# A change to a kernel

A Trainium2 kernel in Tile for eight cores. Each change is traced through the code before it is run; then its result is given, and at the end why.

## The inputs

From the reference program:

~~~python
kernel_name = 'mk_prb_d1_jaxref_r4_faa65b'
~~~

The reference program's inputs, by name, type and shape, before any split over the cores:

~~~text
L0_attn_x: bfloat16 [16, 512, 256]
L0_attn_Wq: bfloat16 [512, 256]
L0_attn_Wkv_down: bfloat16 [64, 256]
L0_attn_Wk_up: bfloat16 [512, 64]
L0_attn_Wv_up: bfloat16 [512, 64]
L0_attn_Wo: bfloat16 [256, 512]
L0_ffn_w_gate: bfloat16 [704, 256]
L0_ffn_w_up: bfloat16 [704, 256]
L0_ffn_w_down: bfloat16 [256, 704]
~~~

## The kernel

This version passes the check below.

~~~python
import concourse.bass as bass
from concourse import mybir
from concourse.kernels.custom_comms.mesh import tile_mesh_allgather_device
from concourse.libnrt import PhysicalAddress, get_dma_mask_from_physical, logical_to_physical_core_id
F32 = mybir.dt.float32
F16 = mybir.dt.float16
BF = mybir.dt.bfloat16
I32 = mybir.dt.int32
U16 = mybir.dt.uint16
A = mybir.AluOpType
AF = mybir.ActivationFunctionType
X = mybir.AxisListType.X
ALL = ("core_a", "core_b", "hbm")
GROUPS = [list(range(8))]
NT = 8
NH = 16
P1 = 3
ET = mybir.EngineType
MANUAL = {ET.PE, ET.DVE, ET.Activation, ET.SP}
NORM_ON_ACT = range(8)
def input_shard_spec():
    return {
        "L0_attn_x": (ALL, None, None),
        "L0_ffn_w_gate": (("core_a", "core_b"), "hbm"),
        "L0_ffn_w_up": (("core_a", "core_b"), "hbm"),
        "L0_ffn_w_down": (ALL, None),
    }
def gather_on_rank0(tc, cc, recv, out, mine):
    for arm in tc.SwitchCoreId([mybir.EngineType.Pool]):
        me = arm.logical % 8
        phys = [logical_to_physical_core_id(arm.logical - me + r, arm.node_id_4, trn_type="TRN2") for r in range(8)]
        masks = [get_dma_mask_from_physical(p, phys[0]) for p in phys]
        to = PhysicalAddress.from_phys(phys[0])
        cc.remote_dma(out[:, me], mine, remote_sem=recv, pid=to.pnc, routing_id=to.rid, dma_engine_mask=masks[me])
        if me == 0:
            cc.wait_inc(recv, sum(m.bit_count() for m in masks), acquire=[out])
def v16(ap):
    return ap.rearrange("p (b j) -> p b j", j=16)
def ajb(ap):
    return ap.rearrange("p (a j b) -> p a j b", a=4, j=16)
def bc(ap):
    return ap.rearrange("p (a b) -> p a b", a=4)[:, :, None, :].to_broadcast([128, 4, 16, 11])
MAGIC = 1.5 * 2.0**22
S14 = 2.0**14
def fp4_round(nc, y):
    yu = y.bitcast(U16)
    nc.vector.tensor_scalar(yu, yu, 255, None, A.add)
    nc.vector.tensor_scalar(yu, yu, 0xFE00, None, A.bitwise_and)
def fp4_exponent(nc, y, e):
    nc.vector.tensor_scalar(e.bitcast(I32), y.bitcast(I32), 0x7F800000, None, A.bitwise_and)
    nc.vector.tensor_scalar(e, e, 1.0, MAGIC, A.max, A.mult)
def fp4_grid(nc, y, e, y3, out, scale_bc):
    nc.gpsimd.tensor_tensor(y, y, e, A.add)
    nc.gpsimd.tensor_tensor(y, y, e, A.subtract)
    return nc.gpsimd.tensor_tensor(out, y3, scale_bc, A.mult)
def kernel(tc, ins, outs):
    nc = tc.nc
    out = outs[0]
    x = ins["L0_attn_x"]
    with (
        tc.sbuf_pool(name="const", bufs=1) as cp,
        tc.sbuf_pool(name="work", bufs=2) as wp,
        tc.sbuf_pool(name="pexp", bufs=3) as ep,
        tc.psum_pool(name="psA", bufs=2) as pA,
        tc.psum_pool(name="psB", bufs=3) as pB,
        tc.psum_pool(name="psC", bufs=3) as pC,
        tc.manual_schedule(engines=MANUAL),
    ):
        due, clock = [], [0]
        def later(n, f, *a):
            due.append((clock[0] + n, f, a))
        def tick():
            now = [d for d in due if d[0] <= clock[0]]
            due[:] = [d for d in due if d[0] > clock[0]]
            for _, f, a in now:
                f(*a)
            clock[0] += 1
        warm = cp.tile([128, 512], BF, name="warm")
        nc.vector.memset(warm[:], 0.0)
        neg = cp.tile([1, 512], F16, name="neg")
        nc.vector.memset(neg[:], -1.0)
        LT = [cp.tile([128, 1024], F16, name=f"LT{i}") for i in range(2)]
        QA = [cp.tile([128, 8, 512], F16, name=f"QA{i}") for i in range(2)]
        LR = [slice(0, 64), slice(64, 128)]
        ZR = [slice(64, 128), slice(0, 64)]
        OR = [slice(64, 65), slice(0, 1)]
        wz = warm[:].bitcast(F16)
        for i, eng in enumerate((nc.vector, nc.gpsimd)):
            eng.memset(LT[i][ZR[i], :], 0.0)
            eng.memset(QA[i][ZR[i], 0:1, :], 0.0)
        def neg_rows():
            for i in range(2):
                nc.sync.dma_start(
                    out=LT[i][OR[i], :].rearrange("p (a n) -> p a n", a=2),
                    in_=neg[:, None, :].to_broadcast([1, 2, 512]),
                )
        def zero_qa(g, n):
            for i in range(2):
                nc.sync.dma_start(out=QA[i][ZR[i], g : g + n, :], in_=wz[ZR[i], None, :].to_broadcast([64, n, 512]))
        xb = cp.tile([128, NT, 256], BF, name="xb")
        xf = x[:, :, :].rearrange("b (t p) d -> p (b t) d", p=128)
        nc.sync.dma_start(out=xb[:, 0:2, :], in_=xf[:, 0:2, :])
        nc.scalar.dma_start(out=xb[:, 2:4, :], in_=xf[:, 2:4, :])
        wkv = cp.tile([64, 256], BF, name="wkv")
        nc.scalar.dma_start(out=wkv[:], in_=ins["L0_attn_Wkv_down"][:, :])
        wk = cp.tile([128, 4, 64], BF, name="wk")
        nc.scalar.dma_start(out=wk[:], in_=ins["L0_attn_Wk_up"][:, :].rearrange("(k p) m -> p k m", p=128))
        wq = cp.tile([128, 4, 256], BF, name="wq")
        nc.scalar.dma_start(out=wq[:], in_=ins["L0_attn_Wq"][:, :].rearrange("(k p) m -> p k m", p=128))
        for i in range(2, 4):
            nc.sync.dma_start(out=xb[:, 2 * i : 2 * i + 2, :], in_=xf[:, 2 * i : 2 * i + 2, :])
        wgu = cp.tile([88, 4, 128], BF, name="wgu")
        nc.sync.dma_start(out=wgu[:, 0:2, :], in_=ins["L0_ffn_w_gate"][:, :].rearrange("(h p) c -> p h c", p=88))
        nc.sync.dma_start(out=wgu[:, 2:4, :], in_=ins["L0_ffn_w_up"][:, :].rearrange("(h p) c -> p h c", p=88))
        wd = cp.tile([32, 704], BF, name="wd")
        nc.sync.dma_start(out=wd[:], in_=ins["L0_ffn_w_down"][:, :])
        neg_rows()
        zero_qa(1, 3)
        wv = cp.tile([128, 4, 64], BF, name="wv")
        nc.sync.dma_start(out=wv[:], in_=ins["L0_attn_Wv_up"][:, :].rearrange("(k p) m -> p k m", p=128))
        wo = cp.tile([128, 2, 512], BF, name="wo")
        nc.sync.dma_start(out=wo[:], in_=ins["L0_attn_Wo"][:, :].rearrange("(k p) m -> p k m", p=128))
        zero_qa(4, 4)
        mhalf = cp.tile([128, 4], F32, name="mhalf")
        nc.vector.memset(mhalf[:], -0.5)
        idf = cp.tile([128, 128], F32, name="idf")
        nc.gpsimd.memset(idf[:], 0.0)
        nc.gpsimd.affine_select(
            out=idf[:], in_=idf[:], compare_op=A.not_equal, fill=1.0, base=0,
            pattern=[[-1, 128]], channel_multiplier=1,
        )
        idh = cp.tile([128, 128], F16, name="idh")
        idb = cp.tile([128, 128], BF, name="idb")
        dummy = cp.tile([128, 4], F32, name="dummy")
        nc.scalar.activation(dummy[:], mhalf[:], AF.Exp)
        Ln = cp.tile([128, NT, 65], F16, name="Ln")
        nc.gpsimd.memset(Ln[:, :, 64:65], 1.0)
        def warm_up(n):
            for _ in range(n):
                pwm = pB.tile([128, 512], F32, name="pwm", tag="B")
                nc.tensor.matmul(pwm[:], warm[:, 0:128], warm[:], start=True, stop=True)
        st = cp.tile([128, NT, 6], F32, name="st")
        mv = cp.tile([128, NT, 2], F32, name="mv")
        rstd = cp.tile([128, NT], F32, name="rstd")
        nmean = cp.tile([128, NT], F32, name="nmean")
        xn = cp.tile([128, NT, 256], F16, name="xn")
        xn32 = cp.tile([128, NT, 256], F32, name="xn32")
        xnT = cp.tile([128, 2, 1024], F16, name="xnT")
        def ln_stats(t0):
            for t in range(t0, t0 + 4):
                nc.vector.bn_stats(st[:, t, :], xb[:, t, :])
                if t > t0:
                    nc.vector.bn_aggr(mv[:, t - 1, :], st[:, t - 1, :])
            nc.vector.bn_aggr(mv[:, t0 + 3, :], st[:, t0 + 3, :])
        def ln_rstd(hb):
            sl = slice(4 * hb, 4 * hb + 4)
            nc.vector.tensor_scalar(rstd[:, sl], mv[:, sl, 1], 1e-5, None, A.add)
            nc.gpsimd.tensor_tensor(rstd[:, sl], rstd[:, sl], mhalf[:], A.pow)
        def ln_xn(t):
            nc.vector.tensor_scalar(xn[:, t, :], xb[:, t, :], mv[:, t, 0:1], rstd[:, t : t + 1], A.subtract, A.mult)
        def ln_nmean(hb):
            sl = slice(4 * hb, 4 * hb + 4)
            nc.vector.scalar_tensor_tensor(nmean[:, sl], mv[:, sl, 0], -1.0, rstd[:, sl], A.mult, A.mult)
        def xn_transpose(hb):
            ts = range(4 * hb, 4 * hb + 4)
            for k in range(2):
                pt = pC.tile([128, 4, 128], F16, name="pt", tag="C")
                for t in ts:
                    nc.tensor.transpose(pt[:, t - 4 * hb, :], xn[:, t, k * 128 : k * 128 + 128], idh[:])
                nc.scalar.copy(xnT[:, k, hb * 512 : hb * 512 + 512], pt[:].rearrange("p a b -> p (a b)"))
        wkvT = cp.tile([128, 2, 128], F16, name="wkvT")
        Mw = cp.tile([128, 2, 4, 128], F16, name="Mw")
        def weights_qk():
            pw = pC.tile([128, 2, 64], BF, name="pw", tag="C")
            for k in range(2):
                nc.tensor.transpose(pw[:, k, :], wkv[:, k * 128 : k * 128 + 128], idb[0:64, 0:64])
            nc.scalar.copy(wkvT[:, :, 0:64], pw[:])
            nc.scalar.copy(wkvT[:, :, 64:128], pw[:])
            for par in range(2):
                pm = pA.tile([128, 2, 4, 64], F32, name="pm", tag="A")
                for mt in range(2):
                    for pr in range(4):
                        nc.tensor.matmul(
                            pm[:, mt, pr, :],
                            wq[64 * par : 64 * par + 64, pr, mt * 128 : mt * 128 + 128],
                            wk[64 * par : 64 * par + 64, pr, :],
                            start=True, stop=True,
                        )
                nc.scalar.mul(Mw[:, :, :, 64 * par : 64 * par + 64], pm[:], 0.125)
        def latents(b):
            tk = slice(b * 512, b * 512 + 512)
            pl = pA.tile([128, 512], F32, name="pl", tag="A")
            for k in range(2):
                nc.tensor.matmul(pl[:], wkvT[:, k, :], xnT[:, k, tk], start=(k == 0), stop=(k == 1))
            nc.vector.tensor_copy(LT[0][0:64, tk], pl[0:64, :])
            return lambda: nc.scalar.copy(LT[1][64:128, tk], pl[64:128, :])
        def latents_n(b):
            pn = pA.tile([128, 4, 64], F32, name="pn", tag="A")
            for t in range(4):
                for k in range(2):
                    nc.tensor.matmul(
                        pn[:, t, :], xnT[:, k, (4 * b + t) * 128 : (4 * b + t + 1) * 128], wkvT[:, k, 0:64],
                        start=(k == 0), stop=(k == 1),
                    )
            nc.scalar.copy(Ln[:, 4 * b : 4 * b + 4, 0:64], pn[:])
        def queries(g, between=None):
            b, pr = divmod(g, 4)
            pq = pC.tile([128, 512], F32, name="pq", tag="C")
            for k in range(2):
                nc.tensor.matmul(
                    pq[:], Mw[:, k, pr, :], xnT[:, k, b * 512 : b * 512 + 512], start=(k == 0), stop=(k == 1)
                )
            nc.scalar.copy(QA[0][0:64, g, :], pq[0:64, :])
            if between:
                between()
            nc.scalar.copy(QA[1][64:128, g, :], pq[64:128, :])
        wguq = cp.tile([88, 4, 128], F16, name="wguq")
        wdq = cp.tile([32, 704], F16, name="wdq")
        wsend = cp.tile([128, 544], F16, name="wsend")
        wall = cp.tile([128, 8, 544], F16, name="wall")
        nc.gpsimd.memset(wsend[64:128, 512:544], 0.0)
        wspec = {
            "gu": (88, 32, wgu[:].rearrange("p a b -> p (a b)")),
            "d": (32, 44, wd[:]),
        }
        wst = {}
        for tag, (P, NB, _) in wspec.items():
            F = NB * 16
            wst[tag] = [
                cp.tile([P, n], d, name=f"w{i}_{tag}") for i, (n, d) in enumerate(((NB, F32), (NB, F32), (F, F16)))
            ]
        def wq_scale(tag):
            P, NB, w = wspec[tag]
            nc.vector.tensor_reduce(wst[tag][0][:], v16(w), X, A.max, apply_absolute_value=True)
        def wq_inv(tag):
            P, NB, w = wspec[tag]
            am, iv, y = wst[tag]
            nc.vector.tensor_scalar(am[:], am[:], S14 / 6.0, 1e-12 * S14, A.mult, A.max)
            nc.vector.reciprocal(iv[:], am[:])
            nc.gpsimd.tensor_tensor(v16(y[:]), v16(w), iv[:, :, None].to_broadcast([P, NB, 16]), A.mult)
        def wq_round(tag):
            am, _, y = wst[tag]
            fp4_round(nc, y[:])
            if tag == "gu":
                nc.gpsimd.tensor_tensor(
                    v16(wguq[:].rearrange("p a b -> p (a b)")), v16(y[:]),
                    am[:, :, None].to_broadcast([88, 32, 16]), A.mult,
                )
            else:
                nc.vector.tensor_tensor(
                    wdq[:].rearrange("p (a j b) -> p a b j", a=4, j=16),
                    y[:].rearrange("p (a b j) -> p a b j", a=4, j=16),
                    am[:].rearrange("p (a b) -> p a b", a=4)[:, :, :, None].to_broadcast([32, 4, 11, 16]), A.mult,
                )
        def send_gu():
            pg = pC.tile([128, 4, 88], F16, name="pg", tag="C")
            for i in range(4):
                nc.tensor.transpose(pg[:, i, :], wguq[:, i, :], idh[0:88, 0:88])
            nc.vector.tensor_copy(
                wsend[:, 0:352].rearrange("p (m j b) -> p m j b", m=2, j=16),
                pg[:].rearrange("p a b -> p (a b)").rearrange("p (m b j) -> p m j b", m=2, j=16),
            )
        def send_d():
            pd = pC.tile([128, 6, 32], F16, name="pd", tag="C")
            for c in range(6):
                n = 128 if c < 5 else 64
                nc.tensor.transpose(pd[0:n, c, :], wdq[:, c * 128 : c * 128 + n], idh[0:32, 0:32])
            ds = wsend[:, 352:544].rearrange("p (c o) -> p c o", c=6)
            nc.vector.tensor_copy(ds[:, 0:5, :], pd[:, 0:5, :])
            nc.vector.tensor_copy(ds[0:64, 5, :], pd[0:64, 5, :])
            later(1, send_all)
        def send_all():
            tile_mesh_allgather_device(tc, wall[:], wsend[:], "R p f -> S p R f", replica_groups=GROUPS)
        wak = wall[:].rearrange("p (a k) n -> p a k n", k=2)
        def w_up(m, k, hf):
            return wak[:, 2 * hf : 2 * hf + 2, k, 176 * m : 176 * m + 176]
        def w_down(c):
            return wall[:, :, 352 + 32 * c : 384 + 32 * c]
        woT = cp.tile([128, 4, 256], BF, name="woT")
        BT = cp.tile([128, 4, 256], F16, name="BT")
        def weights_vo(step):
            if step == 0:
                pwo = pC.tile([128, 4, 256], BF, name="pwo", tag="C")
                for dt_ in range(4):
                    for ot in range(2):
                        nc.tensor.transpose(
                            pwo[:, dt_, ot * 128 : ot * 128 + 128], wo[:, ot, dt_ * 128 : dt_ * 128 + 128], idb[:]
                        )
                nc.scalar.copy(woT[:], pwo[:])
                return
            half = step - 1
            pb = pC.tile([128, 2, 256], F32, name="pb", tag="C")
            for par in range(2):
                ps = slice(64 * par, 64 * par + 64)
                for i in range(2):
                    pr = 2 * half + i
                    nc.tensor.matmul(pb[ps, i, :], wv[ps, pr, :], woT[ps, pr, :], start=True, stop=True)
            nc.scalar.copy(BT[:, 2 * half : 2 * half + 2, :], pb[:])
        xq = cp.tile([128, NT, 256], F16, name="xq")
        xqT = cp.tile([128, 2, 1024], F16, name="xqT")
        def normal_x(t2):
            for t in (t2, t2 + 1):
                nc.scalar.activation(
                    xn32[:, t, :], xb[:, t, :], AF.Identity, bias=nmean[:, t : t + 1], scale=rstd[:, t : t + 1]
                )
        quant_ops = {}
        fl = "p t (b j) -> p (t b) j"
        qx = {}
        def qx_am(t2):
            am = wp.tile([128, 32], F32, name="am_x", bufs=4)
            nc.vector.tensor_reduce(
                am[:], xn32[:, t2 : t2 + 2, :].rearrange(fl, j=16), X, A.max, apply_absolute_value=True
            )
            qx[t2] = am
        def qx_y(t2):
            am = qx[t2]
            nc.vector.tensor_scalar(am[:], am[:], 1.0 / 6.0, 1e-12, A.mult, A.max)
            iv = wp.tile([128, 32], F32, name="iv_x", bufs=4)
            nc.vector.reciprocal(iv[:], am[:])
            y = wp.tile([128, 512], F32, name="y_x", bufs=4)
            nc.gpsimd.tensor_tensor(
                v16(y[:]), xn32[:, t2 : t2 + 2, :].rearrange(fl, j=16), iv[:, :, None].to_broadcast([128, 32, 16]),
                A.mult,
            )
            qx[t2] = am, y
        def qx_e(t2):
            am, y = qx[t2]
            e = wp.tile([128, 512], F32, name="e_x", bufs=3)
            fp4_exponent(nc, y[:], e[:])
            quant_ops[t2] = fp4_grid(
                nc, y[:], e[:], v16(y[:]), xq[:, t2 : t2 + 2, :].rearrange(fl, j=16),
                am[:, :, None].to_broadcast([128, 32, 16]),
            )
        def xq_transpose(t2):
            px = pC.tile([128, 2, 2, 128], F16, name="px", tag="C")
            for i in range(2):
                for k in range(2):
                    nc.tensor.transpose(px[:, k, i, :], xq[:, t2 + i, k * 128 : k * 128 + 128], idh[:])
            nc.scalar.copy(xqT[:, :, t2 * 128 : t2 * 128 + 256], px[:].rearrange("p k t c -> p k (t c)"))
        On = cp.tile([128, NT, 512], F16, name="On")
        OT = cp.tile([128, 4, 1024], F16, name="OT")
        mcs, PTs, pos_ = {}, {}, {}
        def head(h):
            g, par = divmod(h, 2)
            return g, par, g // 4, g % 4
        def s_max(h, qt):
            g, par, b, pr = head(h)
            if par == 0 and qt == 0:
                mcs[g] = wp.tile([128, 2, 4], F16, name="mc", bufs=3)
            ps = pB.tile([128, 512], F32, name="ps", tag="B")
            nc.tensor.matmul(
                ps[:], QA[par][:, g, qt:512:4], LT[par][:, b * 512 : b * 512 + 512], start=True, stop=True
            )
            return g, par, qt, ps
        def s_max_reduce(g, par, qt, ps):
            nc.vector.tensor_reduce(mcs[g][:, par, qt : qt + 1], ps[:], X, A.max)
            if qt == 3:
                nc.sync.dma_start(out=QA[par][OR[par], g, :], in_=mcs[g][:, par, :])
        def scores(h, kt):
            g, par, b, pr = head(h)
            if kt == 0:
                PTs[h] = ep.tile([128, 4, 512], F16, name="PT")
            sT = pA.tile([128, 512], F32, name="sT", tag="A")
            ks = slice((4 * b + kt) * 128, (4 * b + kt) * 128 + 128)
            nc.tensor.matmul(sT[:], LT[par][:, ks], QA[par][:, g, :], start=True, stop=True)
            nc.scalar.activation(PTs[h][:, kt, :], sT[:], AF.Exp)
        def av(h, qt):
            g, par, b, pr = head(h)
            if qt == 0:
                pos_[h] = pC.tile([128, 4, 65], F32, name="po", tag="C")
            for kt in range(4):
                nc.tensor.matmul(
                    pos_[h][:, qt, :], PTs[h][:, kt, qt * 128 : qt * 128 + 128], Ln[:, 4 * b + kt, :],
                    start=(kt == 0), stop=(kt == 3),
                )
            if qt == 3:
                rl = wp.tile([128, 4], F32, name="rl", bufs=4)
                nc.vector.reciprocal(rl[:], pos_[h][:, :, 64])
                later(1, norm, h, rl)
        def norm(h, rl):
            g, par, b, pr = head(h)
            po = pos_[h]
            hh = 2 * pr + par
            if h in NORM_ON_ACT:
                for q in range(4):
                    nc.scalar.mul(On[:, 4 * b + q, hh * 64 : hh * 64 + 64], po[:, q, 0:64], rl[:, q : q + 1])
            else:
                nc.vector.tensor_tensor(
                    On[:, 4 * b : 4 * b + 4, hh * 64 : hh * 64 + 64], po[:, :, 0:64],
                    rl[:, :, None].to_broadcast([128, 4, 64]), A.mult,
                )
            if h % 2 == 1:
                later(2, o_transpose, h // 2)
        def o_transpose(g):
            b, pr = divmod(g, 4)
            pot = pC.tile([128, 4, 128], F16, name="pot", tag="C")
            for qt in range(4):
                nc.tensor.transpose(pot[:, qt, :], On[:, 4 * b + qt, pr * 128 : pr * 128 + 128], idh[:])
            nc.scalar.copy(OT[:, pr, b * 512 : b * 512 + 512], pot[:].rearrange("p a b -> p (a b)"))
        def scores2(s, i):
            qh, h = s // 4, 12 + s % 4
            g, par, b, pr = head(h)
            if i == 0:
                PTs[NH + s] = ep.tile([128, 4, 256], F16, name="PT2")
            pool, tag = (pA, "A") if s < 2 or i == 0 else (pB, "B")
            sT = pool.tile([128, 2, 256], F32, name="sT2", tag=tag)
            for k in range(2):
                ks = slice((4 + 2 * i + k) * 128, (4 + 2 * i + k) * 128 + 128)
                nc.tensor.matmul(
                    sT[:, k, :], LT[par][:, ks], QA[par][:, g, 256 * qh : 256 * qh + 256], start=True, stop=True
                )
            nc.scalar.activation(PTs[NH + s][:, 2 * i : 2 * i + 2, :], sT[:], AF.Exp)
        def av2(s, i):
            if i == 0:
                pos_[NH + s] = pC.tile([128, 2, 65], F32, name="po2", tag="C")
            po = pos_[NH + s]
            for kt in range(4):
                nc.tensor.matmul(
                    po[:, i, :], PTs[NH + s][:, kt, i * 128 : i * 128 + 128], Ln[:, 4 + kt, :],
                    start=(kt == 0), stop=(kt == 3),
                )
            if i == 1:
                rl = wp.tile([128, 2], F32, name="rl2", bufs=4)
                nc.vector.reciprocal(rl[:], po[:, :, 64])
                later(1, norm2, s, rl)
        def norm2(s, rl):
            qh, hh_ = s // 4, 4 + s % 4
            po = pos_[NH + s]
            t0 = 4 + 2 * qh
            if s < 0:
                for q in range(2):
                    nc.scalar.mul(On[:, t0 + q, hh_ * 64 : hh_ * 64 + 64], po[:, q, 0:64], rl[:, q : q + 1])
            else:
                nc.vector.tensor_tensor(
                    On[:, t0 : t0 + 2, hh_ * 64 : hh_ * 64 + 64], po[:, :, 0:64],
                    rl[:, :, None].to_broadcast([128, 2, 64]), A.mult,
                )
            if s % 2 == 1:
                later(2, o_transpose2, 2 + s % 4 // 2, qh)
        def o_transpose2(pr, qh):
            t0 = 4 + 2 * qh
            pot = pC.tile([128, 2, 128], F16, name="pot2", tag="C")
            for q in range(2):
                nc.tensor.transpose(pot[:, q, :], On[:, t0 + q, pr * 128 : pr * 128 + 128], idh[:])
            nc.scalar.copy(OT[:, pr, t0 * 128 : t0 * 128 + 256], pot[:].rearrange("p a b -> p (a b)"))
        hh = cp.tile([128, NT, 704], F16, name="hh")
        mine = cp.tile([128, NT, 256], BF, name="mine")
        acc = cp.tile([128, 4, 256], F32, name="acc")
        hqT_s = {}
        hq_s = [cp.tile([128, 768], BF, name=f"hq{i}") for i in range(3)]
        for i in range(3):
            nc.gpsimd.memset(hq_s[i][:, 704:768], 0.0)
        def ffn_up(t, hf):
            pgu = []
            for m, pool, tag in ((0, pA, "A"), (1, pC, "C")):
                p2 = pool.tile([128, 2, 176], F32, name="p2" + tag, tag=tag)
                for k in range(2):
                    nc.tensor.matmul(
                        p2[:], xqT[:, k, t * 128 : t * 128 + 128], w_up(m, k, hf), start=(k == 0), stop=(k == 1)
                    )
                pgu.append(p2)
            sg = wp.tile([128, 2, 176], F32, name="sg", bufs=3)
            nc.scalar.activation(sg[:], pgu[0][:], AF.Silu)
            later(1, ffn_h, t, hf, sg, pgu)
        def ffn_h(t, hf, sg, pgu):
            nc.vector.scalar_tensor_tensor(
                hh[:, t, 352 * hf : 352 * hf + 352].rearrange("p (a n) -> p a n", a=2),
                sg[:], 2.0**-7, pgu[1][:], A.mult, A.mult,
            )
        def ffn_quant(t):
            hm = wp.tile([128, 44], F32, name="hm", bufs=5)
            nc.vector.tensor_reduce(
                hm[:], hh[:, t, :].rearrange("p (a j b) -> p a b j", a=4, j=16), X, A.max, apply_absolute_value=True
            )
            later(1, ffn_quant1, t, hm)
        def ffn_quant1(t, hm):
            nc.vector.tensor_scalar(hm[:], hm[:], 2.0**21 / 6.0, 1e-12 * 2.0**14, A.mult, A.max)
            hi = wp.tile([128, 44], F32, name="hi", bufs=4)
            nc.vector.reciprocal(hi[:], hm[:])
            later(1, ffn_quant2, t, hm, hi)
        def ffn_quant2(t, hm, hi):
            hi16 = wp.tile([128, 44], F16, name="hi16", bufs=4)
            nc.vector.tensor_scalar(hi16[:], hi[:], 128.0, 60000.0, A.mult, A.min)
            yh = wp.tile([128, 704], F16, name="yh", bufs=3)
            nc.gpsimd.tensor_tensor(ajb(yh[:]), ajb(hh[:, t, :]), bc(hi16[:]), A.mult)
            later(2, ffn_quant3, t, hm, yh)
        def ffn_quant3(t, hm, yh):
            fp4_round(nc, yh[:])
            nc.gpsimd.tensor_tensor(ajb(hq_s[t % 3][:, 0:704]), ajb(yh[:]), bc(hm[:]), A.mult)
        def hq_transpose(t):
            pht = pC.tile([128, 6, 128], BF, name="pht", tag="C")
            for c in range(6):
                nc.tensor.transpose(pht[:, c, :], hq_s[t % 3][:, c * 128 : c * 128 + 128], idb[:])
            hqT = wp.tile([128, 6, 128], BF, name="hqT", bufs=4)
            if t < 4:
                nc.scalar.copy(hqT[:], pht[:])
            else:
                nc.vector.tensor_copy(hqT[:], pht[:])
            hqT_s[t] = hqT
        def ffn_down(t, prs):
            hqT = hqT_s.pop(t)
            pf = pC.tile([128, 256], F32, name="pf", tag="C")
            nc.tensor.matmul(pf[:], idb[:], xb[:, t, :], start=True, stop=False)
            for pr in prs:
                nc.tensor.matmul(pf[:], OT[:, pr, t * 128 : t * 128 + 128], BT[:, pr, :], start=False, stop=False)
            pf3 = pf[:].rearrange("p (r o) -> p r o", r=8)
            for c in range(6):
                nc.tensor.matmul(pf3, hqT[:, c, :], w_down(c), start=False, stop=(c == 5))
            if len(prs) == 4:
                nc.scalar.copy(mine[:, t, :], pf[:])
            else:
                nc.scalar.copy(acc[:, t - 4, :], pf[:])
        pf2s = {}
        def attn_out(t, prs):
            if prs[0] == 0:
                pf2s[t] = pB.tile([128, 256], F32, name="pf2", tag="B")
            pf = pf2s[t]
            for pr in prs:
                nc.tensor.matmul(
                    pf[:], OT[:, pr, t * 128 : t * 128 + 128], BT[:, pr, :], start=(pr == 0), stop=(pr == 3)
                )
            if prs[-1] == 3:
                nc.vector.tensor_tensor(mine[:, t, :], pf[:], acc[:, t - 4, :], A.add)
        of = out[:, :, :].rearrange("(r b) (t p) d -> p r b t d", r=8, p=128)
        CH = ((0, 2), (2, 2), (4, 2), (6, 1), (7, 1))
        evs = {t0: cp.tile([128, 8, n, 256], BF, name=f"every{t0}") for t0, n in CH}
        def clear_out():
            with tc.issue_after(quant_ops[6].ins):
                for e in evs.values():
                    nc.gpsimd.memset(e[:].bitcast(F32), 0.0)
        def send_out(i):
            t0, n = CH[i]
            gather_on_rank0(tc, cc, cc.sems[i], evs[t0][:], mine[:, t0 : t0 + n, :])
            if t0 < 6:
                later(6, store_out, i)
            else:
                store_out(i)
        def store_out(i):
            t0, n = CH[i]
            for t in range(n):
                nc.sync.dma_start(out=of[:, :, t0 // 4, t0 % 4 + t, :], in_=evs[t0][:, :, t, :])
        maxes = [(h, qt) for h in range(NH) for qt in range(4)]
        pend = []
        def next_max(n=1):
            for _ in range(n):
                if maxes:
                    pend.append(s_max(*maxes.pop(0)))
        def reduce_max(n=2):
            for _ in range(n):
                if pend:
                    s_max_reduce(*pend.pop(0))
        warm_up(9)
        nc.vector.tensor_copy(idb[:], idf[:])
        nc.vector.tensor_copy(idh[:], idf[:])
        weights_qk()
        warm_up(3)
        ln_stats(0)
        ln_rstd(0)
        wq_scale("gu")
        ln_nmean(0)
        normal_x(0)
        for t in range(4):
            ln_xn(t)
        xn_transpose(0)
        wq_inv("gu")
        qx_am(0)
        qx_y(0)
        lt1 = latents(0)
        queries(0, lt1)
        wq_round("gu")
        qx_e(0)
        next_max(3)
        normal_x(2)
        reduce_max(1)
        next_max(1)
        reduce_max(1)
        queries(1)
        next_max(1)
        reduce_max(2)
        next_max(2)
        wq_scale("d")
        wq_inv("d")
        send_gu()
        latents_n(0)
        qx_am(2)
        reduce_max(1)
        next_max(1)
        tick()
        qx_y(2)
        reduce_max(1)
        next_max(1)
        ln_stats(4)
        ln_rstd(1)
        tick()
        later(0, wq_round, "d")
        later(0, queries, 2)
        later(1, qx_e, 2)
        later(1, ln_nmean, 1)
        later(2, send_d)
        later(1, normal_x, 4)
        later(2, qx_am, 4)
        later(3, qx_y, 4)
        later(3, xq_transpose, 0)
        later(3, normal_x, 6)
        later(4, queries, 3)
        later(5, qx_am, 6)
        later(6, qx_e, 4)
        later(6, qx_y, 6)
        later(7, xq_transpose, 2)
        later(8, qx_e, 6)
        for t in range(4, 8):
            later(8 + (t - 4), ln_xn, t)
        later(11, xq_transpose, 4)
        later(13, xn_transpose, 1)
        later(15, xq_transpose, 6)
        later(17, lambda: latents(1)())
        later(19, latents_n, 1)
        later(20, queries, 4)
        for h in range(P1):
            for i in range(4):
                scores(h, i)
                reduce_max()
                if i == 3:
                    for qt in range(4):
                        later(2 + qt, av, h, qt)
                tick()
                next_max()
        later(4, clear_out)
        for t in range(NT):
            for hf in range(2):
                ffn_up(t, hf)
                reduce_max()
                tick()
                if (2 * t + hf) % 4 != 3:
                    next_max()
        for n in range(1, 4):
            later((0, 1, 6, 11)[n], queries, 4 + n)
        for n in range(3):
            later((14, 16, 18)[n], weights_vo, n)
        with tc.collective(replica_groups=GROUPS, shared_outs=[e[:] for e in evs.values()], sems=len(CH)) as cc:
            for i in range(NT):
                t = (i + 4) % 8
                q = 4 * i + 1
                later(q, ffn_quant, t)
                later(q + 8, hq_transpose, t)
                d = q + 11
                later(d, ffn_down, t, range(4 if t < 4 else 0))
                if t in (1, 3):
                    later(d + 1, send_out, t // 2)
            n0 = 4 * (8 - P1)
            later(n0 + 26, attn_out, 6, range(2))
            later(n0 + 27, attn_out, 7, range(2))
            later(n0 + 30, attn_out, 4, range(4))
            later(n0 + 31, attn_out, 5, range(4))
            later(n0 + 32, send_out, 2)
            for h in range(P1, 12):
                for i in range(4):
                    scores(h, i)
                    reduce_max()
                    if i == 3:
                        for qt in range(4):
                            later(2 + qt, av, h, qt)
                    tick()
                    next_max()
            for s in range(8):
                for i in range(2):
                    scores2(s, i)
                    reduce_max()
                    if i == 1:
                        for q in range(2):
                            later(2 + q, av2, s, q)
                    tick()
                    next_max()
            while due:
                tick()
            for t in (6, 7):
                attn_out(t, range(2, 4))
                send_out(t - 3)
~~~

## The check

Each version is built for the chip and then run in the instruction-level simulator with its race detector on. The run must end, and the outputs must be finite and agree with the reference within bounds. A version can fail by a data race, a semaphore race, a deadlock, NaN or inf, wrong values, a read of memory that it has not written, or a refusal by the build. The simulator fills memory that was never written with NaN and refuses most reads of bytes that still belong to an earlier tile. Tile gives a tile its slot at its first write; tiles of one tag take their slots in the order in which the code first writes them, while other ready work may be reordered; a deadlock over slots is found when the kernel is built. The race detector takes semaphore waits and drains, with what follows from them, as order. Queue order serves between TensorE's matmuls and transposes, except in the row-tile case below; on another engine it does not order a compute instruction's write after an earlier compute instruction's read, whatever the distance. It also counts as data races, when nothing orders them, two engines on one PSUM bank and 32-partition quadrant, reads included; two matmuls from different row tiles of one tiling mode into one bank and quadrant; and two Pool instructions in which different Q7 cores both read or both write the same 16 partitions, the cores being counted from each operand's start partition. A wait on an engine's compute instruction covers its earlier compute instructions. Most reads of SBUF or PSUM bytes last written under another tensor's name are refused, padding included.

## Change 1, to the kernel above

~~~diff
--- before.py
+++ after.py
@@ -16,7 +16,7 @@
 NH = 16
 P1 = 3
 ET = mybir.EngineType
-MANUAL = {ET.PE, ET.DVE, ET.Activation, ET.SP}
+MANUAL = {ET.SP}
 NORM_ON_ACT = range(8)
 def input_shard_spec():
     return {
@@ -189,13 +189,13 @@
                 nc.scalar.mul(Mw[:, :, :, 64 * par : 64 * par + 64], pm[:], 0.125)
         def latents(b):
             tk = slice(b * 512, b * 512 + 512)
-            pl = pA.tile([128, 512], F32, name="pl", tag="A")
+            pl = pC.tile([128, 512], F32, name="pl", tag="C")
             for k in range(2):
                 nc.tensor.matmul(pl[:], wkvT[:, k, :], xnT[:, k, tk], start=(k == 0), stop=(k == 1))
             nc.vector.tensor_copy(LT[0][0:64, tk], pl[0:64, :])
             return lambda: nc.scalar.copy(LT[1][64:128, tk], pl[64:128, :])
         def latents_n(b):
-            pn = pA.tile([128, 4, 64], F32, name="pn", tag="A")
+            pn = pC.tile([128, 4, 64], F32, name="pn", tag="C")
             for t in range(4):
                 for k in range(2):
                     nc.tensor.matmul(
@@ -452,7 +452,7 @@
             nc.gpsimd.memset(hq_s[i][:, 704:768], 0.0)
         def ffn_up(t, hf):
             pgu = []
-            for m, pool, tag in ((0, pA, "A"), (1, pC, "C")):
+            for m, pool, tag in ((0, pC, "C"), (1, pA, "A")):
                 p2 = pool.tile([128, 2, 176], F32, name="p2" + tag, tag=tag)
                 for k in range(2):
                     nc.tensor.matmul(
~~~

### Trace

1. Hunks, in order.
 - `MANUAL` drops PE, DVE and Activation; only SP keeps code order. No buffer moves, but PSUM order on three engines is now the scheduler's.
 - `latents`: `pl` [128,512] F32 (2 KiB, one bank) moves from tag A (2 slots) to C (3 slots).
 - `latents_n`: `pn` [128,4,64] F32 (1 KiB) moves from A to C.
 - `ffn_up`: the m=0 (gate) tile now takes C, the m=1 (up) tile takes A. 176·2·4 = 1408 bytes, one bank each.

2. Space: pools stay 2+3+3 = 8 banks and no moved tile exceeds 2 KiB. Operands keep engine and memory kind. `pgu[0]` is still m=0 and feeds Silu; `pgu[1]` is still the up product in `ffn_h`. The arithmetic is unchanged.

3. Does `pl` on C block itself? `latents(0)` takes a C slot; its second reader, `lt1`, runs inside `queries(0, lt1)`, after `pq` has taken another C slot. That makes two of three. The next C tile comes after both are read in code. `later(17, lambda: latents(1)())` reads both halves at once. Closed by the `between()` call placed before the next C acquisition.

4. `pn`: eight matmuls, then one `nc.scalar.copy(Ln[...], pn[:])`. It is held for one call only and closes.

5. A during the FFN loop. Trip n writes up(n); `later(1, ffn_h, ...)` at clock c is due at c+1. Trip 0 takes slot 0; its tick runs nothing for it. Trip 1 takes slot 1 and its tick runs `ffn_h` for trip 0. Trip 2 can then reuse slot 0. A middle trip, 8, finds trip 6 released by trip 7's tick. At the end, the tick of trip 15 releases up(14), `scores(3, 0)` takes that slot, and the following tick releases up(15). Two slots suffice even in code order.

6. C during the same loop. `po` lives from `av` qt=0 to `norm`, four ticks later, so two heads overlap for about one tick. The gate tile needs only Silu, which does not need the up tile. `sg` has three buffers against two pending `ffn_h`. `pq`, `px`, `pt`, `pl` and `pn` are each emptied in the call that writes them. At most two long holders plus one short leaves a slot moving.

7. Can free scheduling plus the in-order SP close a cycle? SP's row DMA waits on `s_max_reduce`, which waits on `ps` in B, written earlier in code. `mc` has three buffers and is freed by that DMA. `pf2` for 6 and 7 holds two B slots to the end; n0 = 4·5 = 20, so they start at relative ticks 46 and 47. The third slot serves `sT2` and `pf2` 4 and 5. Tile 4 runs at 50; the last qh=0 `o_transpose2` comes from s=3: tick 43, +3 for `av2` i=1, +1, +2 = 49. No release depends on a later tile of its own tag.

8. Free PE order and accumulation bits. `av` puts four groups into one bank, each `start=(kt == 0)`. The Trainium skill's PSUM page says such a start clears the bits of the whole bank and quadrant, so qt=1 kt=0 issued between qt=0 kt=0 and kt=1 would lose a partial sum. Could that happen when exp of kt=0 finishes first? Tile's dependency tracking is at bank level; same-bank TensorE pairs within a tensor receive queue order, so the groups keep code order. The same line covers `pn`. The scheduler's own code is left out.

9. Row tiles: `pm` uses a new tile per `par`. `pb` mixes row tiles 0 and 64 in one bank, but `pb[ps, i, :]` puts them on different partition halves, hence different quadrants. Closed.

10. Data order on freed DVE and ACT: `QA` rows are read by `s_max`, written by the SP DMA, then read by `scores`. Emission order is unchanged because ticks are unchanged, and Tile tracks these overlapping accesses. In-place chains such as `fp4_round` are likewise tracked. No hidden engine state crosses instructions here.

11. Pool: `issue_after(quant_ops[6].ins)` concerns Pool, which was never manual. `qx_e(6)` runs at clock 10, `clear_out` at 18, so the key exists. `send_out` depends on `mine`; its semaphores are one per chunk and unchanged.

12. Weighing: no certain fault was found. The riskiest new access is the group-by-group accumulation into `po` under free PE order, closed by the bank-level order of step 8. Residual risks are a lost group order and a slot deadlock at build, which steps 5 to 7 argue against. The forecast is a pass.

Verdict before the run: it passes the check (chance of passing: 73 in 100).

### Result

The version passed the check.

## Why change 1 passed

A near version deadlocked:

~~~text
concourse.bass_interp.DeadlockException: Deadlock detected!
Tile pl_717 (needed by I-718, InstMatmult from kernel.py::194) is waiting for a slot of tag 'A' of pool 'psA' (bufs=2); all of that tag's slots are held by p2A_688, p2A_711.
If the tiles on a line above must be live at the same time, raise bufs= for their tag or give some of them another tag.
Core 0, ins I-719, InstMatmult from kernel.py::194 deadlocked waiting for instruction I-718, InstMatmult from kernel.py::194 to start in instruction I-719
Core 0, ins I-720, InstTensorCopy from kernel.py::195 deadlocked waiting for instruction I-719, InstMatmult from kernel.py::194 to complete in instruction I-720
[cut]
~~~

From that version to this one:

~~~diff
--- before.py
+++ after.py
@@ -17,5 +17,5 @@
 P1 = 3
 ET = mybir.EngineType
-MANUAL = {ET.PE, ET.DVE, ET.Activation, ET.SP}
+MANUAL = {ET.SP}
 NORM_ON_ACT = range(8)
 def input_shard_spec():
@@ -190,5 +190,5 @@
         def latents(b):
             tk = slice(b * 512, b * 512 + 512)
-            pl = pA.tile([128, 512], F32, name="pl", tag="A")
+            pl = pC.tile([128, 512], F32, name="pl", tag="C")
             for k in range(2):
                 nc.tensor.matmul(pl[:], wkvT[:, k, :], xnT[:, k, tk], start=(k == 0), stop=(k == 1))
@@ -196,5 +196,5 @@
             return lambda: nc.scalar.copy(LT[1][64:128, tk], pl[64:128, :])
         def latents_n(b):
-            pn = pA.tile([128, 4, 64], F32, name="pn", tag="A")
+            pn = pC.tile([128, 4, 64], F32, name="pn", tag="C")
             for t in range(4):
                 for k in range(2):
~~~

The weak place is tag A, with two slots, while `ffn_up` puts the up tile on A. `later(1, ffn_h, ...)` releases that tile a tick later, whereas Silu releases a gate tile at once.

At clock 19, FFN trip 5 has just made its up tile and trip 4's is unread. `tick()` runs due entries in insertion order, so `latents(1)`, queued at clock 2, precedes trip 4's `ffn_h`, queued at clock 18. The near version has `pl` on A: its message shows `pl_717` waiting with both slots held by `p2A_688` and `p2A_711`. Both versions share the swapped `ffn_up`, so the name `p2A` marks up tiles, and by the tick count they are those of trips 4 and 5. I-720, the copy of `pl`, waits in turn. With DVE in `MANUAL`, the releasing `ffn_h` stands behind that copy, which closes the cycle; that end of it is cut from the message.

`pl = pC.tile(..., tag="C")` removes it: in that tick C's gate tile is freed by Silu and `po` of head 2 holds one slot. `pn` at clock 21 would also find both A slots held by up tiles, but its reader is `nc.scalar.copy`, so nothing of `pn` stands before `ffn_h` on DVE and no such cycle closes; it moves too, without a shown need. `MANUAL = {ET.SP}` would also let `ffn_h` overtake the copy; which change alone suffices is not run.

The deciding rule, first writes within a tag in code order and a slot reused only once released, comes from the check's text and the message.

On a chip. No chip run of this version is shown, and a pass in the simulator leaves that open.

The trace in hindsight. The forecast was right. Step 5 decided it: two A slots carry the up tiles because trip n−2 is released in the tick of trip n−1. In code order that holds only with `pl` off A, which the step does not say; step 3 examines `pl` on C without asking what it left behind. The last sentence of step 7 is false, though harmless: `pf2` 6 and 7 are released only after `o_transpose2` of qh=1, which needs the `sT2` tiles of s=6 and 7 at i=1, first written in tag B after both; the third B slot is what serves them. Recounted and holding: clocks 10 and 18, relative ticks 46, 47, 49 and 50, eight banks, and four ticks of life for `po`. Step 12 ranked the `po` groups above the A slots, and the near run points to the latter. Steps 8 and 10 rested on scheduler code left out; the pass settles them for the simulated schedule only.

To carry over. When a swap of pool tags lengthens how long a tile holds its slot, list the other tiles of that tag by the order in which deferred calls actually run, and check whether an in-order engine places the release behind a tile that needs the slot.
